# Normalized latent and context attention followed by group-routed mixture of experts

A Trainium2 kernel in raw Bass, and a series of changes to it. Each change is traced through the code, then its result is given.

`Plan` builds one list, `plan.tasks`, by placing tasks in numbered slots according to an estimated load per engine, and every engine walks that list and runs its own share of each task. Attention goes through 16 blocks of (batch, query half, head pair); each step computes `scores` into `ps_s`, takes the exponential on ScalarE into `probs`, and accumulates `values` in `ps_o`. Side work such as projections, key preparation, maxima and expert choice rotates through the three `ps_u` banks in the order of `units`, and Pool scatters the chosen rows to expert slots in DRAM. The weights of the first 39 experts are loaded by sync into memory that attention no longer uses, in three groups counted by `w_early0` to `w_early2`. Semaphore counts, most of them derived from the plan, order the engines and transfers.

## The inputs

The reference program's inputs, by name, type and shape:

~~~text
x: float32 [4, 1024, 256]
ctx_768: float32 [4, 77, 192]
mask_BxS2_bk0: bool [4, 77]
L0_xattn_ln_x_g: float32 [192]
L0_xattn_ln_x_b: float32 [192]
L0_xattn_ln_l_g: float32 [256]
L0_xattn_ln_l_b: float32 [256]
L0_xattn_qn_g: float32 [64]
L0_xattn_kn_g: float32 [64]
L0_xattn_Wq: float32 [256, 256]
L0_xattn_Wkv: float32 [512, 192]
L0_xattn_Wlkv: float32 [512, 256]
L0_xattn_Wo: float32 [256, 256]
L0_xattn_bo: float32 [256]
L0_ffn_gate_w: float32 [64, 256]
L0_ffn_gate_bias: float32 [64]
L0_ffn_w_gate: float32 [64, 256, 128]
L0_ffn_w_up: float32 [64, 256, 128]
L0_ffn_w_down: float32 [64, 128, 256]
~~~

## The kernel

This version passes the check below. Parts that the changes do not touch are left out, as marked.

~~~python
from contextlib import ExitStack
import numpy as np
import concourse.bass as bass
from concourse import mybir
F32 = mybir.dt.float32
F32R = mybir.dt.float32r
BF16 = mybir.dt.bfloat16
U32 = mybir.dt.uint32
I32 = mybir.dt.int32
U8 = mybir.dt.uint8
ALU = mybir.AluOpType
ACT = mybir.ActivationFunctionType
AX = mybir.AxisListType
P = 128
B, S, D = 4, 1024, 256
NCTX, DCTX = 77, 192
H, DH = 4, 64
PR = H // 2
TPB = S // P
QT = 4
QW = QT * P
NKT = TPB + 1
NCP = NCTX + 1
NK = S + NCP
VW = DH + 1
VP = 3 * DH
NSC = 3
E, TOPK, G, TG, CAP = 64, 8, 8, 4, 256
EG = E // G
I = 128
ROUTE_SCALE = 2.5
NTOK = B * S
DUMP = CAP
ROW = D + 1 + E
LN_EPS = 1e-5
RMS_EPS = 1e-8
BIG = 1e30
MAGIC = 0x5F3759DF
SIDE = 3
RING = 8
JOIN_PARTS = 8
W_FREE = (16, 22, 39)
W_BUFS = W_FREE[-1]
NPR = 3
KEY_PAIRS = (NKT + 1) // 2
def key_order(b):
    return (0, 1, 2, 3, 4, 5, 6, 7, TPB) if b == 0 else (4, 5, 6, 7, 0, 1, 2, 3, TPB)
COST = {"z": {"act": 0.6}, "ln_turn": {"pe": 0.25, "act": 0.95}, "qk": {"pe": 1.75, "act": 1.2},
        "v": {"pe": 0.9, "act": 0.4, "dve": 0.7}, "rs": {"dve": 0.7}, "norm": {"pool": 1.8}, "norm_q": {"pool": 1.5},
        "hi": {"act": 1.7}, "lo": {"pool": 1.3}, "ql": {"pool": 1.8}, "q_turn": {"pe": 0.45, "act": 0.6},
        "k_turn": {"pe": 0.45, "act": 0.6}, "kv_done": {}, "stats": {"dve": 0.9}, "x_next": {},
        "max": {"pe": 0.45, "dve": 1.4}, "max_ctx": {"pe": 0.6, "dve": 0.5}, "neg": {"dve": 0.4},
        "qb": {"pe": 0.9, "act": 1.2}, "residual": {"pool": 3.2}, "proj": {"pe": 0.9, "dve": 1.1}, "store": {},
        "hn_scale": {"dve": 0.7}, "hn": {"act": 0.6}, "hn_turn": {"pe": 0.25, "act": 0.4},
        "logits": {"pe": 0.45, "act": 0.25}, "gates": {"dve": 0.9}, "group_sums": {"dve": 2.2}, "groups": {"dve": 0.9},
        "group_ids": {"dve": 0.9}, "mask_groups": {"dve": 1.2}, "bar_groups": {"dve": 0.9}, "best": {"dve": 0.9},
        "replace": {"dve": 1.2}, "chosen": {"dve": 0.8}, "count": {"dve": 0.8}, "pos": {"pe": 0.6, "dve": 0.9},
        "slots": {"dve": 1.5}, "slot_ids": {"dve": 0.4}, "weights": {"dve": 1.2}, "scale_weights": {"dve": 1.0},
        "scat": {"pool": 1.2}, "scale": {"dve": 1.3}, "lag": {}}
SCORES, VALUES, COPIES = {"pe": 0.95, "act": 1.2}, {"pe": 1.75}, {"act": 2.4}
SLOT = 2.4
STATS_PIECES = 9
CHOICE = ("gates", "group_sums", "groups", "group_ids", "mask_groups", "bar_groups", "best", "replace", "chosen",
          "count", "pos", "slots", "slot_ids", "weights", "scale_weights")
ROUTING = ("proj", "store", "hn_scale", "hn", "residual", "hn_turn", "logits", *CHOICE)
FILLS = 4
HALF_SCATTERS = 16 * QT * TOPK
PHASE = 2 * NKT * PR
KEY_PACE = 4
ROOM = 1
START = -60
HALVES = ((0, QT // 2), (QT // 2, QT))
def passes_of(blk):
    b, x, pr = blk
    return HALVES if b == B - 1 and pr == PR - 1 else ((0, QT),)
class Plan:
    def __init__(self):
        self.tasks, self.units, self.steps, self.blocks, self.passes = [], [], [], [], []
        self.slots, self.load, self.at, self.newest, self.routed = {}, {}, {}, {}, []
        order = [(b, x, pr) for b in range(B) for x in range(2) for pr in range(PR)]
        n_slots = PHASE * 2 * B
        steps, value_slot = [], []
        for n, blk in enumerate(order):
            split = passes_of(blk)
            for i, part in enumerate(split):
                steps += [(*blk, kt, *part) for kt in range(NKT)]
                if len(split) == 1:
                    value_slot += [2 * NKT * n + 2 * kt + 1 for kt in range(NKT)]
                else:
                    value_slot += [2 * NKT * n + NKT * i + kt for kt in range(NKT)]
            for g in range(2 * NKT * n, 2 * NKT * (n + 1)):
                if len(split) == 1:
                    self.fill(g, SCORES if g % 2 == 0 else VALUES)
                else:
                    self.fill(g, {e: (SCORES.get(e, 0.0) + VALUES.get(e, 0.0)) / 2 for e in ("pe", "act")})
            self.fill(2 * NKT * (n + 1) - 1, COPIES)
        self.keys(0, START, START, 3)
        self.maxima((0, 0, 0), START, -3)
        for n, blk in enumerate(order):
            split = passes_of(blk)
            for i, (q0, q1) in enumerate(split):
                self.scales(blk, 2 * NKT * n + 2 * NKT * (i + 1) // len(split), q0, q1)
        self.put(("residual", 0, 0), 0)
        for b in range(B):
            a = 2 * PHASE * b
            for n, blk in enumerate([(b, 0, 1), (b, 1, 0), (b, 1, 1)]):
                self.maxima(blk, a + 2 * NKT * n, a + 2 * NKT * (n + 1) - 4)
            if b + 1 < B:
                self.stats(b + 1, a - 10 if b else a)
                self.keys(b + 1, a, a + PHASE, KEY_PACE)
                self.maxima((b + 1, 0, 0), a + PHASE + 2 * NKT, a + 2 * PHASE - 4)
            for x in range(2):
                if (b, x) != (0, 0) and (b, x) != (B - 1, 1):
                    self.route((b, 0) if x else (b - 1, 1), a + PHASE * x + 4, 0, QT)
        for x in range(2):
            for i, (q0, q1) in enumerate(HALVES):
                self.route((B - 1, x), 2 * PHASE * (B - 1) + PHASE * (x + 1) + NKT * (i - 1), q0, q1)
        for g in range(START, 0):
            for t in self.slots.get(g, ()):
                self.add(*t)
        self.add("scores", *steps[0])
        n = 0
        for g in range(n_slots):
            done = value_slot[n] == g
            if (not done or value_slot[n - 1] == g - 1) and n + 1 < len(steps):
                self.add("scores", *steps[n + 1])
            if done:
                self.add("values", *steps[n])
                n += 1
            for t in self.slots.get(g, ()):
                self.add(*t)
            if done and steps[n - 1][3] == NKT - 1:
                self.add("o_copy", *steps[n - 1][:3], *steps[n - 1][4:])
        for g in sorted(self.slots):
            if g >= n_slots:
                for t in self.slots[g]:
                    self.add(*t)
    def fill(self, g, cost):
        for e, c in cost.items():
            at = g
            while c > 0:
                have = self.load.get((e, at), 0.0)
                part = min(c, max(SLOT - have, 0.0))
                self.load[(e, at)] = have + part
                c -= part
                at += 1
    def put(self, t, first, after=(), room=ROOM):
        first = max([first, self.newest.get(t[0], first)] + [self.at[k] + hop for k, hop in after])
        cost = COST[t[0]]
        def over(g):
            return max([0.0] + [self.load.get((e, g), 0.0) + c - SLOT for e, c in cost.items()])
        g = min(range(first, first + room + 1), key=over)
        self.slots.setdefault(g, []).append(t)
        for e, c in cost.items():
            self.load[(e, g)] = self.load.get((e, g), 0.0) + c
        self.at[t] = self.newest[t[0]] = g
        return g
    def chain(self, tasks, first, after=(), pace=0):
        for n, t in enumerate(tasks):
            self.put(t, first + int(pace * n), after)
            nxt = tasks[n + 1][0] if n + 1 < len(tasks) else ""
            hurried = t[1] == B - 1 and t[0] in ROUTING and nxt not in ("hn_turn", "logits", "pos")
            after = [(t, 0 if nxt and (hurried or set(COST[nxt]) == set(COST[t[0]])) else 1)]
        return after
    def scales(self, blk, first, q0, q1):
        self.chain([("scale", *blk, q) for q in range(q0, q1)], first + 1, pace=1)
    def stats(self, b, first):
        self.put(("x_next", b), first, [(("z", b - 1, TPB), 1)])
        self.chain([("stats", b, n) for n in range(STATS_PIECES)], first, [(("x_next", b), 4)])
    def keys(self, b, first, free, pace):
        begin = max(first, self.at[("stats", b, STATS_PIECES - 1)] + 1 if b else first)
        for pair in range(KEY_PAIRS):
            tiles = key_order(b)[2 * pair:2 * pair + 2]
            for j in tiles:
                n = key_order(b).index(j)
                self.put(("z", b, j), begin + int(pace * n), [(("v", b, key_order(b)[n - 2]), 1)] if n >= 2 else [])
                self.put(("ln_turn", b, j), first, [(("z", b, j), 1)])
                read = [(("lo", b, pair - 2), 1), (("ql", b, pair - 2), 1)] if pair >= 2 else []
                self.put(("qk", b, j), first, [(("ln_turn", b, j), 1)] + read)
                self.put(("v", b, j), first, [(("qk", b, j), 1)])
            after = self.chain([("rs", b, pair, n) for n in range(4)], first, [(("v", b, tiles[-1]), 1)])
            after = self.chain([("norm", b, pair)] + ([("norm_q", b, pair)] if pair < KEY_PAIRS - 1 else []), first, after)
            turned = [(("k_turn", b, key_order(b)[2 * pair - 1]), 1), (("ql", b, pair - 1), 1)] if pair else []
            self.put(("hi", b, pair), first, after + turned)
            self.put(("lo", b, pair), first, [(("hi", b, pair), 1)])
            if pair < KEY_PAIRS - 1:
                late = free if tiles[0] < QT else first
                self.put(("ql", b, pair), late, [(("lo", b, pair), 0)])
                for j in tiles:
                    self.put(("q_turn", b, j), late, [(("hi", b, pair), 1)])
            for j in tiles:
                self.put(("k_turn", b, j), first, [(("lo", b, pair), 1)])
        self.put(("kv_done", b), first, [(("k_turn", b, TPB), 1), (("ql", b, KEY_PAIRS - 2), 0)])
    def maxima(self, blk, first, due):
        b, x, pr = blk
        halves = (0, 1) if b == 0 else (1, 0)
        tasks = [("max", b, x, pr, t, half) for half in halves for t in range(QT)]
        tasks += [("max_ctx", b, x, 2 * pr), ("max_ctx", b, x, 2 * pr + 1)]
        if first > 0:
            first = max(first, self.at[("kv_done", b)] + 1)
        pace = max(due - 3 - first, 0) / len(tasks)
        after = [(("neg", *self.last_blk), 1)] if first > 0 else []
        for n, t in enumerate(tasks):
            made = [(("k_turn", b, QT * t[5] + QT - 1 if t[0] == "max" else TPB), 1), (("q_turn", b, QT * x + QT - 1), 1)]
            self.put(t, first + int(pace * n), after + made, 1)
        self.put(("neg", *blk), first, [(tasks[-1], 1), (tasks[-3], 1)], 0)
        self.put(("qb", *blk), first, [(("neg", *blk), 1), (("ql", b, KEY_PAIRS - 2), 1)], 0)
        self.last_blk = blk
    def route(self, half, first, t0, t1):
        b, x = half
        parts = [(t, t + 1) for t in range(t0, t1)] if x and t0 else [(t0, t1)]
        after = self.chain(self.route_tasks(b, x, t0, t1), first, [(("scale", b, x, PR - 1, t1 - 1), 1)])
        for part in parts:
            tasks = [(kind, b, x, *part) for kind in CHOICE]
            self.routed = self.chain(tasks, first, after + self.routed)
            for q in range(*part):
                for k in range(TOPK):
                    n = (q - part[0]) * TOPK + k
                    wait = n // 2 if (b, x) >= (B - 2, 1) else n
                    self.put(("scat", b, x, q, k), self.at[tasks[-1]] + 1 + wait, self.routed, 2)
    def add(self, kind, *args):
        if kind in ("ln_turn", "qk", "v", "q_turn", "k_turn", "max_ctx", "proj", "hn_turn", "logits", "pos"):
            self.units.append((kind, *args))
        if kind in ("max", "qb"):
            self.units += [(kind, *args, i) for i in range(2)]
        if kind == "scores":
            self.steps.append(args)
            if args[3] == 0:
                self.passes.append(args[:3] + args[4:])
                if args[4] == 0:
                    self.blocks.append(args[:3])
        self.tasks.append((kind, *args))
    def route_tasks(self, b, x, t0, t1):
        tiles = range(t0, t1)
        out = [("proj", b, x, t) for t in tiles]
        if t1 == QT:
            out.append(("store", b, x))
        out += [("hn_scale", b, x, n, t0, t1) for n in range(4)]
        out += [("hn", b, x, t) for t in tiles]
        if t1 == QT and (b, x) != (B - 1, 1):
            out.append(("residual", b, 1) if x == 0 else ("residual", b + 1, 0))
        for t in tiles:
            out.append(("hn_turn", b, x, t))
            if t > t0:
                out.append(("logits", b, x, t - 1))
        return out + [("logits", b, x, t1 - 1)]
def build(nc, a, out):
    with ExitStack() as ctx:
        def sem(name):
            return ctx.enter_context(nc.semaphore(name))
        slot_rows = nc.dram_tensor("slot_rows", [E * CAP, ROW], F32).ap()
        odd_sum = nc.dram_tensor("odd_sum", [NTOK + DUMP, D], F32).ap()
        names = ["x_loaded", "ctx_loaded", "wqkv_in", "wkvx_in", "qk_g_in", "misc_in", "mask_loaded", "mask_made",
                 "const_made", "empty_made", "pads_made", "filled", "vec_step", "pool_step", "stats_done", "z_made", "unit_full",
                 "emptied_act", "emptied_vec", "squares_summed", "rs_made", "normed", "hi_made", "lo_made", "ql_made",
                 "kb_copied0", "kb_copied1", "neg_made", "scores_full", "probs_made", "values_done",
                 "o_copied", "o_scaled", "xres_loaded", "xres_based", "x2_stored", "hn_scaled", "hn_made", "sel_made",
                 "slots_made", "rows_made", "scattered0", "scattered1",
                 *[f"w_early{n}" for n in range(3)], *[f"w_loaded{n}" for n in range(W_BUFS)],
# ... lines 260 to 262 left out
def rsqrt(v, link, x, shifted, y, t, pieces=range(4)):
    if 0 in pieces:
        link(v.tensor_scalar(shifted, x.bitcast(U32), 1, None, ALU.logical_shift_right))
        link(v.tensor_scalar(y.bitcast(I32), shifted, -1.0, float(MAGIC), ALU.mult, ALU.add))
    for n in pieces:
        if n > 0:
            link(v.scalar_tensor_tensor(t, y, -0.5, y, ALU.mult, ALU.mult))
            link(v.tensor_tensor(t, t, x, ALU.mult))
            link(v.scalar_tensor_tensor(y, t, 1.5, y, ALU.add, ALU.mult))
def layernorm_stats(v, link, s, m, b, piece):
    eps_v, scale, scale2, half, shifted = (m[n] for n in ("st_v", "ln_s", "st_r", "st_t", "st_i"))
    mean, var = m["mv"][:, :, 0], m["mv"][:, :, 1]
    lat = slice(0, TPB)
# ... lines 276 to 305 left out
def program(nc, a, out, slot_rows, odd_sum, s, ctx):
    def sb(name, shape, dt=F32):
        return ctx.enter_context(nc.sbuf_tensor(name, shape, dt))
    with ExitStack() as first:
        def sb_first(name, shape, dt=F32):
            return first.enter_context(nc.sbuf_tensor(name, shape, dt))
        pool_mem = sb_first("pool", [P, PR * NKT * VP + TPB * D + 4 * 2 * D])
        K = [sb_first("K0", [P, H, NK], F32R), sb_first("K1", [P, H, NK], F32R)]
# ... lines 314 to 348 left out
    V = [pool_mem[:, 0:x_at].rearrange("p (g t d) -> p g t d", g=PR, t=NKT), V1[:]]
# ... lines 350 to 386 left out
    ps_s = ctx.enter_context(nc.psum_tensor("ps_s", [P, NSC, QW], F32))
    ps_o = ctx.enter_context(nc.psum_tensor("ps_o", [P, 2, QW], F32))
    ps_u = ctx.enter_context(nc.psum_tensor("ps_u", [P, SIDE, 512], F32))
    m = locals()
    def parts(t, count, size):
        return [t[:, size * n:size * (n + 1)] for n in range(count)]
    w_at = parts(pool_2, 8, 3 * D) + parts(K0_2, 5, 3 * D) + parts(Q1a_2, 2, 3 * D) + parts(QL1a_2, 1, 3 * D)
    w_at += parts(Q0_2, 2, 3 * D) + parts(QL0_2, 1, 3 * D) + parts(sq_2, 1, 3 * D) + parts(st_2, 2, 3 * D)
    w_at += parts(K1_2, 5, 3 * D) + parts(Kb_2, 5, 3 * D) + parts(probs_2, 4, 3 * D) + parts(Q1b_2, 2, 3 * D)
    w_at += parts(qbT1_2, 1, 3 * D)
    xr = parts(wqkv_2, 2, 2 * ROW) + parts(wkvx_2, 1, 2 * ROW) + parts(rows0_2, 2, 2 * ROW)
    xr += parts(rows1_2, 2, 2 * ROW) + parts(qbT0_2, 1, 2 * ROW)
    xr = [k.rearrange("p (t r) -> p t r", t=2) for k in xr]
    y_out = [k.rearrange("p (t d) -> p t d", t=2) for k in parts(V1_2, 6, 2 * D) + parts(oT_2, 2, 2 * D)]
    xT = [k.rearrange("p (c q) -> p c q", c=2) for k in parts(QL1b_2, 2, 2 * CAP)]
    silu, hid = parts(xres_2, 4, CAP)[0:2], parts(xres_2, 4, CAP)[2:4]
    row_ids = sb("row_ids", [P, RING, 2], U32)
    ps_x, ps_g, ps_y = (k.rearrange("p b (t q) -> p b t q", t=2) for k in (ps_s[:, 0:2], ps_u[:, 0:2], ps_o[:, 0:2]))
    slots_dram = slot_rows.rearrange("(e p t) r -> e p t r", p=P, t=2)
    plan = Plan()
    units, steps, blocks = plan.units, plan.steps, plan.blocks
    unit_no = {u: i for i, u in enumerate(units)}
    step_no = {u: i for i, u in enumerate(steps)}
    block_no = {u: i for i, u in enumerate(blocks)}
    pass_no = {u: i for i, u in enumerate(plan.passes)}
    scaled_no = {(*k[1:3], k[4]): n for n, k in enumerate(t for t in plan.tasks if t[0] == "hn_scale" and t[3] == 3)}
    logit_units = [u for u in units if u[0] == "logits"]
    turn_units = [u for u in units if u[0] == "hn_turn"]
    pos_units = [u for u in units if u[0] == "pos"]
    part_no = {(*u[1:3], q): n for n, u in enumerate(pos_units) for q in range(u[3], u[4])}
    def owner(u):
        return "vec" if u[0] in ("max", "max_ctx", "proj", "pos") else "act"
    emptied = []
    for i, u in enumerate(units):
        emptied.append(sum(owner(w) == owner(u) for w in units[:i + 1]))
    def bank(u):
        return ps_u[:, unit_no[u] % SIDE, :]
    def wait_full(eng, u):
        eng.wait_ge(s["unit_full"], unit_no[u] + 1)
    def wait_empty(eng, u):
        eng.wait_ge(s["emptied_" + owner(u)], emptied[unit_no[u]])
    def wait_pass(eng, blk, q0, q1):
        eng.wait_ge(s["values_done"], NKT * (pass_no[(*blk, q0, q1)] + 1))
    def wait_block(eng, blk):
        wait_pass(eng, blk, *passes_of(blk)[-1])
    def rows_of(j):
        return P if j < TPB else NCTX
    def queries(b, x):
        return (Q0, QL0) if x == 0 else (Q1[b % 2], QL1[b % 2])
    quarters = st[:].rearrange("p c a (g e) d -> p (c a g) (e d)", e=2).rearrange("p k (f d) -> p k f d", f=4)
    def raw_pairs(at):
        return raw[:, at % 2].rearrange("p c a (g e) d -> p (c a g) e d", e=2)
    def made(b, j, each=NKT, of=1):
        return each * b + key_order(b).index(j) // of
    def of_tiles(pair):
        return slice(0, 4 * PR) if pair < KEY_PAIRS - 1 else slice(2 * PR, 3 * PR)
    def ql_count(at):
        return (KEY_PAIRS - 1) * (at // KEY_PAIRS) + min(at % KEY_PAIRS + 1, KEY_PAIRS - 1)
    def keys_of(pair):
        return slice(2 * PR, of_tiles(pair).stop)
    def norms(r, at, pair):
        flat = r[:, at % 2].rearrange("p c a h -> p (c a h)")
        return flat if pair < KEY_PAIRS - 1 else flat[:, 2 * H:3 * H]
# ... lines 450 to 452 left out
    with ExitStack() as inner, nc.Block() as block:
        inner.enter_context(nc.allow_non_contiguous_dma(reason="small constants"))
        @block.sync
        def _(sp):
            def fill_slots(half):
                mine = slice(half * E // 2, (half + 1) * E // 2)
                sp.dma_start(slot_rows.rearrange("(e p t) r -> p e (t r)", p=P, t=2)[:, mine, :],
                             empty.rearrange("p t r -> p (t r)").unsqueeze(1).to_broadcast([P, E // 2, 2 * ROW])
                             ).then_inc(s["filled"], 16)
            def copy_kb(b, pr):
                for h in range(2 * pr, 2 * pr + 2):
                    high = slice(0, DH) if h % 2 == 0 else slice(DH, 2 * DH)
                    sp.dma_start(Kb[0:DH, h, 0:NK].bitcast(F32), K[b % 2][high, h, :].bitcast(F32)
                                 ).then_inc(s[f"kb_copied{pr}"], 16)
# ... lines 467 to 481 left out
            for t in plan.tasks:
                kind = t[0]
                if kind == "kv_done":
# ... lines 485 to 489 left out
                    if b == 0:
                        copy_kb(0, 1)
                elif kind == "o_copy" and t[2:4] == (1, 1):
                    b = t[1]
                    if b + 1 < B:
                        wait_block(sp, t[1:4])
                        copy_kb(b + 1, 1)
                    if b == B - 2:
                        sp.wait_ge(s["z_made"], NKT * B)
                        sp.wait_ge(s["lo_made"], KEY_PAIRS * B)
                        sp.wait_ge(s["ql_made"], (KEY_PAIRS - 1) * B)
                        for e in range(W_FREE[0]):
                            sp.dma_start(w_at[e], a["wexp"][e]).then_inc(s["w_early0"], 16)
                elif kind == "o_copy" and t[1:4] == (B - 1, 0, PR - 1) and t[5] == QT:
                    wait_block(sp, t[1:4])
                    sp.wait_ge(s["squares_summed"], NKT * B)
                    for e in range(W_FREE[0], W_FREE[1]):
                        sp.dma_start(w_at[e], a["wexp"][e]).then_inc(s["w_early1"], 16)
                elif kind == "store":
                    b, x = t[1:]
                    wait_empty(sp, ("proj", b, x, QT - 1))
                    sp.dma_start(out_dram[b][:, QT * x:QT * x + QT, :], xres[:]).then_inc(s["x2_stored"], 16)
                elif kind == "residual":
                    b, x = t[1:]
                    before = 2 * b + x
                    if before:
# ... lines 516 to 518 left out
                elif kind == "x_next":
# ... lines 520 to 523 left out
                    if b == 1:
# ... lines 525 to 527 left out
                        sp.dma_start(odd_sum.rearrange("(p t) d -> p t d", p=P),
                                     rows[1][:, 0:1, 0:D].to_broadcast([P, (NTOK + DUMP) // P, D])
                                     ).then_inc(s["filled"], 16)
            wait_block(sp, (B - 1, 1, PR - 1))
            for e in range(W_FREE[1], W_FREE[2]):
                sp.dma_start(w_at[e], a["wexp"][e]).then_inc(s["w_early2"], 16)
            def load_rows(e):
                sp.dma_start(xr[e % RING], slots_dram[e]).then_inc(s[f"x_in{e % RING}"], 16)
# ... lines 536 to 547 left out
        def _(pool):
            n_pool = 0
            def link(ins):
                nonlocal n_pool
                n_pool += 1
                ins.then_inc(s["pool_step"], 1)
                pool.wait_ge(s["pool_step"], n_pool)
# ... lines 555 to 576 left out
            def scatter(b, x, q, k):
                n = part_no[(b, x, q)]
                if k == 0:
                    pool.wait_ge(s["slots_made"], n + 1)
                    pool.wait_ge(s["rows_made"], n + 1)
                    pool.wait_ge(s["hn_made"], QT * (2 * b + x) + q + 1)
                    pool.wait_ge(s["filled"], 16 * FILLS)
                pool.indirect_dma_start(
                    out=slot_rows, out_offset=bass.IndirectOffsetOnAxis(ap=slot_idx[x][:, q, k:k + 1], axis=0),
                    in_=rows[x][:, q, :], in_offset=None, bounds_check=E * CAP - 1,
                    oob_is_err=False).then_inc(s[f"scattered{x}"], 16)
            for t in plan.tasks:
# ... lines 589 to 618 left out
                elif kind == "ql":
# ... lines 620 to 624 left out
                    if b > x:
                        wait_full(pool, ("qb", b - 1 - x, x, PR - 1, 1))
                    for i in range(2):
                        mine = slice(PR * i, PR * (i + 1))
# ... lines 629 to 660 left out
        def _(pe):
            def free_bank(u):
                if unit_no[u] >= SIDE:
                    wait_empty(pe, units[unit_no[u] - SIDE])
            pe.wait_ge(s["const_made"], 1)
            for t in plan.tasks:
# ... lines 667 to 709 left out
                elif kind == "max":
                    b, x, pr, tile, half = t[1:]
                    if (x, pr) == (0, 0):
                        wait_empty(pe, ("k_turn", b, QT * half + QT - 1))
                        wait_empty(pe, ("q_turn", b, QT - 1))
                    for i in range(2):
# ... lines 716 to 736 left out
                elif kind == "qb":
                    b, x, pr = t[1:]
                    pe.wait_ge(s["neg_made"], 2 * PR * b + PR * x + pr + 1)
                    pe.wait_ge(s["ql_made"], (KEY_PAIRS - 1) * (b + 1))
                    for hh in range(2):
# ... lines 742 to 765 left out
                elif kind == "values":
# ... lines 767 to 769 left out
                    if kt == 0:
                        if n == 0:
                            pe.wait_ge(s["pads_made"], 4)
                        else:
                            pe.wait_ge(s["o_copied"], pass_no[(b, x, pr, q0, q1)])
                    for hh in range(2):
                        pe.wait_ge(s["probs_made"], 2 * n + hh + 1)
# ... lines 777 to 779 left out
                elif kind == "proj":
                    b, x, tile = t[1:]
                    pe.wait_ge(s["o_scaled"], QT * block_no[(b, x, PR - 1)] + tile + 1)
                    if (b, x, tile) == (0, 0, 0):
                        pe.wait_ge(s["misc_in"], 16 * 4)
# ... lines 785 to 794 left out
                elif kind == "logits":
                    n = logit_units.index(t)
                    wait_empty(pe, ("hn_turn",) + t[1:])
                    for c in range(2):
                        i = pe.matmul(bank(t)[:, 0:E], hnT[:, n % 2, c, :], gate[:, c, :],
                                      start=(c == 0), stop=(c == 1))
                    i.then_inc(s["unit_full"], 1)
                elif kind == "pos":
                    n = pos_units.index(t)
                    if n == 0:
                        pe.wait_ge(s["const_made"], 2)
                    pe.wait_ge(s["sel_made"], n + 1)
                    first, end = t[3:]
                    for tile in range(first, end):
# ... lines 809 to 814 left out
            def turn(e):
                pe.wait_ge(s[f"x_in{e % RING}"], 16 * (e // RING + 1))
                if e >= 2:
                    pe.wait_ge(s["turned_copied"], e - 1)
                for k in range(2):
                    for t in range(2):
                        i = pe.transpose(ps_x[:, e % 2, k, t * P:(t + 1) * P], xr[e % RING][:, t, k * P:(k + 1) * P],
                                         ident[:])
                i.then_inc(s["rows_turned"], 1)
# ... lines 824 to 838 left out
            def down(e):
                pe.wait_ge(s["h_made"], e + 1)
                if e >= 2:
                    pe.wait_ge(s["y_made"], e - 1)
                for t in range(2):
                    i = pe.matmul(ps_y[:, e % 2, t, :], hid[e % 2][:, t * P:(t + 1) * P],
                                  w_at[e % W_BUFS][:, 4 * I:4 * I + D], start=True, stop=True)
                i.then_inc(s["y_full"], 1)
# ... lines 847 to 856 left out
        def _(act):
            for t in plan.tasks:
# ... lines 859 to 900 left out
                elif kind == "v":
                    b, j = t[1:]
                    rj = rows_of(j)
                    if j == key_order(b)[0] and b >= 2:
                        wait_block(act, (b - 2, 1, PR - 1))
                    v_pairs = V[b % 2].rearrange("p g t (k d) -> p g t k d", d=DH)
                    act.activation(v_pairs[0:rj, :, j, 0:3:2, :], bank(t)[0:rj, 0:D].rearrange(
                        "p (g k d) -> p g k d", g=PR, k=2), ACT.Copy).then_inc(s["emptied_act"], 1)
                elif kind == "hi":
                    b, pair = t[1:]
# ... lines 911 to 920 left out
                elif kind == "q_turn":
# ... lines 922 to 924 left out
                    if b and j == 0:
                        wait_block(act, (b - 1, 0, PR - 1))
                    act.activation(dst[:, :, at * P:(at + 1) * P], bank(t).rearrange("p (h q) -> p h q", h=H), ACT.Copy
                                   ).then_inc(s["emptied_act"], 1)
# ... lines 929 to 934 left out
                elif kind == "qb":
                    b, x, pr = t[1:]
                    n = block_no[(b, x, pr)]
                    if n >= 2:
                        wait_block(act, blocks[n - 2])
                    for hh in range(2):
                        wait_full(act, (*t, hh))
                        act.activation(qbT[n % 2][:, hh, :], bank((*t, hh))[0:VW, :], ACT.Copy
                                       ).then_inc(s["emptied_act"], 1)
                elif kind == "scores":
                    b, x, pr, kt, q0, q1 = t[1:]
                    n, mine = step_no[t[1:]], slice(P * q0, P * q1)
                    if n >= NPR:
                        act.wait_ge(s["values_done"], n - NPR + 1)
                    if b == 0 and kt == TPB:
                        act.wait_ge(s["mask_made"], 1)
                    rk = rows_of(kt)
                    for hh in range(2):
                        u = 2 * n + hh
                        act.wait_ge(s["scores_full"], u + 1)
                        if kt < TPB:
                            act.activation(probs[:, n % NPR, hh, mine], ps_s[:, u % NSC, mine], ACT.Exp
                                           ).then_inc(s["probs_made"], 1)
                        else:
                            act.activation(probs[0:rk, n % NPR, hh, mine], ps_s[0:rk, u % NSC, mine], ACT.Exp,
                                           bias=mask_bias[:, b:b + 1]).then_inc(s["probs_made"], 1)
                elif kind == "o_copy":
                    b, x, pr, q0, q1 = t[1:]
                    n, mine = block_no[t[1:4]], slice(P * q0, P * q1)
                    wait_pass(act, t[1:4], q0, q1)
                    if pr == 0 and n:
                        wait_full(act, ("proj", *blocks[n - 1][:2], QT - 1))
                    if n:
                        act.wait_ge(s["o_scaled"], QT * n)
                    for hh in range(2):
                        own, other = slice(DH * hh, DH * (hh + 1)), slice(DH * (1 - hh), DH * (2 - hh))
                        act.activation(oT[own, pr, mine], ps_o[own, hh, mine], ACT.Copy)
                        i = act.activation(den[own, mine], ps_o[other, hh, mine], ACT.Copy)
                    i.then_inc(s["o_copied"], 1)
                elif kind == "hn":
                    b, x, tile = t[1:]
                    if (b, x, tile) in scaled_no:
                        act.wait_ge(s["hn_scaled"], scaled_no[(b, x, tile)] + 1)
                    if tile == 0:
                        if b == 0:
                            act.wait_ge(s["filled"], 16 * FILLS)
                        else:
                            act.wait_ge(s[f"scattered{x}"], HALF_SCATTERS * b)
                    act.activation(rows[x][:, tile, 0:D], xres[:, tile, :], ACT.Identity,
                                   scale=c_y[:, tile:tile + 1], bias=c_nb[:, tile:tile + 1]).then_inc(s["hn_made"], 1)
                elif kind == "hn_turn":
                    n = turn_units.index(t)
                    if n >= 2:
                        wait_full(act, logit_units[n - 2])
                    act.activation(hnT[:, n % 2, :, :], bank(t)[:, 0:2 * P].rearrange("p (c q) -> p c q", c=2),
                                   ACT.Copy).then_inc(s["emptied_act"], 1)
                elif kind == "logits":
                    b, x, tile = t[1:]
                    if tile == 0 and 2 * b + x:
                        act.wait_ge(s["sel_made"], sum(u[1:3] < (b, x) for u in pos_units))
                    act.activation(th[:, tile, :], bank(t)[:, 0:E], ACT.Tanh, scale=0.5
                                   ).then_inc(s["emptied_act"], 1)
            def copy(e):
                act.wait_ge(s["rows_turned"], e + 1)
                if e >= 2:
                    act.wait_ge(s["gate_up"], e - 1)
                act.activation(xT[e % 2], ps_x[:, e % 2, :, :], ACT.Copy).then_inc(s["turned_copied"], 1)
            def gate_of(e):
                act.wait_ge(s["gate_up"], e + 1)
                if e >= 2:
                    act.wait_ge(s["h_made"], e - 1)
                act.activation(silu[e % 2], ps_g[:, e % 2, 0, :], ACT.Silu).then_inc(s["silu_made"], 1)
# ... lines 1007 to 1014 left out
        def _(v):
            n_vec = 0
            def link(ins):
                nonlocal n_vec
                n_vec += 1
                ins.then_inc(s["vec_step"], 1)
                v.wait_ge(s["vec_step"], n_vec)
# ... lines 1022 to 1037 left out
            for t in plan.tasks:
# ... lines 1039 to 1102 left out
                elif kind == "hn_scale":
# ... lines 1104 to 1109 left out
                    if piece == 3:
                        v.scalar_tensor_tensor(c_nb[:, t0:t1], mvC[:, t0:t1, 0], -1.0, c_y[:, t0:t1], ALU.mult, ALU.mult
                                               ).then_inc(s["hn_scaled"], 1)
                elif kind == "gates":
                    n_part += 1
                    wait_empty(v, ("logits", b, x, tiles.stop - 1))
                    link(v.tensor_scalar(sc_, th[:, tiles, :], 1.0, 0.5, ALU.add, ALU.mult))
                    link(v.tensor_tensor(sfc_, sc_, gate_bias[:].unsqueeze(1).to_broadcast([P, n_tiles, E]), ALU.add))
# ... lines 1118 to 1166 left out
                elif kind == "count":
                    for q in range(*t[3:]):
                        i = v.tensor_tensor(carry[:, q + 1, :], carry[:, q, :], selb[:, q, :], ALU.add)
                        if q < tiles.stop - 1:
                            link(i)
                    i.then_inc(s["sel_made"], 1)
                elif kind == "pos":
                    if n_part == 1:
# ... lines 1175 to 1179 left out
                elif kind == "slots":
                    wait_empty(v, ("pos", *t[1:]))
                    v.wait_ge(s["sel_made"], n_part)
                    if tiles.stop == QT:
                        link(v.tensor_copy(carry[:, 0, :], carry[:, QT, :]))
# ... lines 1185 to 1207 left out
            def hidden(e):
                v.wait_ge(s["silu_made"], e + 1)
                if e >= 2:
                    v.wait_ge(s["y_full"], e - 1)
                v.tensor_tensor(hid[e % 2], silu[e % 2], ps_g[:, e % 2, 1, :], ALU.mult).then_inc(s["h_made"], 1)
            def weigh(e):
                r = e % RING
                v.wait_ge(s["y_full"], e + 1)
                if e >= RING:
                    v.wait_ge(s[f"added{e % 2}"], 32 * ((e - RING) // 2 + 1))
                for t in range(2):
                    v.tensor_scalar(y_out[r][:, t, :], ps_y[:, e % 2, t, :], xr[r][:, t, D + 1 + e:D + 2 + e], None, ALU.mult)
                v.tensor_copy(row_ids[:, r, :].unsqueeze(2), xr[r][:, :, D:D + 1]).then_inc(s["y_made"], 1)
# ... lines 1221 to 1225 left out
def kernel(x, ctx_768, mask_BxS2_bk0, L0_xattn_ln_x_g, L0_xattn_ln_x_b, L0_xattn_ln_l_g, L0_xattn_ln_l_b,
# ... lines 1227 to 1230 left out
    def chunks(wt, rows):
        return wt.reshape(-1, rows, wt.shape[-1]).transpose(1, 0, 2)
# ... lines 1233 to 1256 left out
    for name, value in data.items():
        arrays[f"in_{name}"] = np.ascontiguousarray(value)
        aps[name] = nc.dram_tensor(f"in_{name}", value.shape, mybir.dt.from_np(value.dtype),
                                   kind="ExternalInput").ap()
    out = nc.dram_tensor("out_rows", (NTOK + DUMP, D), F32, kind="ExternalOutput").ap()
# ... lines 1262 to 1265 left out
~~~

## The check

Each version is built for the chip and then run in the instruction-level simulator with its race detector on. The run must end, and the outputs must be finite and agree with the reference within bounds. A version can fail by a data race (a PSUM bank conflict among them), a semaphore race, a deadlock, NaN or inf, wrong values, a read of memory that it has not written, or a refusal by the build. The simulator fills memory that was never written with NaN and refuses most reads of bytes that still belong to an earlier tile.

## Change 1, to the kernel above

~~~diff
--- before.py
+++ after.py
@@ -158,9 +158,7 @@
     def chain(self, tasks, first, after=(), pace=0):
         for n, t in enumerate(tasks):
             self.put(t, first + int(pace * n), after)
-            nxt = tasks[n + 1][0] if n + 1 < len(tasks) else ""
-            hurried = t[1] == B - 1 and t[0] in ROUTING and nxt not in ("hn_turn", "logits", "pos")
-            after = [(t, 0 if nxt and (hurried or set(COST[nxt]) == set(COST[t[0]])) else 1)]
+            after = [(t, 0 if n + 1 < len(tasks) and set(COST[tasks[n + 1][0]]) == set(COST[t[0]]) else 1)]
         return after
     def scales(self, blk, first, q0, q1):
         self.chain([("scale", *blk, q) for q in range(q0, q1)], first + 1, pace=1)
~~~

The change drops the `hurried` case from `chain`, so the last batch's routing tasks are spaced by the same rule as all other chained tasks. Two things are to be checked: whether every wait in the resulting task order can be met by work that its own engine does not hold back, and whether each `ps_u` bank, rotated in the order of `units`, is emptied before its next matmul.

Every engine walks the one list `plan.tasks`. In `chain` a hop is 0 or 1, `put` appends within a slot, and `newest` keeps each kind in order, so a routing task stays behind its predecessor; the longer hops move batch 3's routing later. Outside the chains, `o_copy` of (3, 1, 0), in slot 269, waits for `proj` (3, 0, 3). The scales of (3, 0, 1) end in slot 254, so that `proj` lands by 257. `residual` (3, 1) lands by 268, and `proj` (3, 1, 0) starts in 282 or later. `count` of (3, 0, 2, 4) falls before 280, and `logits` (3, 1, 0) in 285 or later. The awaited work stands earlier in the list.

`add` appends to `units` in the same walk. `free_bank` waits for the unit `SIDE` = 3 places earlier, and `emptied` counts per `owner` from that same list. The Trainium skill's PSUM page says ScalarE and VectorE queues are strict FIFO and matmuls complete in program order, so a count names the same unit for producer and consumer in any order. Each bank is emptied before its next matmul.

Verdict: it passes the check.

Result: the version passed the check.

## Change 2, to the kernel above

~~~diff
--- before.py
+++ after.py
@@ -500,7 +500,7 @@
                         sp.wait_ge(s["ql_made"], (KEY_PAIRS - 1) * B)
                         for e in range(W_FREE[0]):
                             sp.dma_start(w_at[e], a["wexp"][e]).then_inc(s["w_early0"], 16)
-                elif kind == "o_copy" and t[1:4] == (B - 1, 0, PR - 1) and t[5] == QT:
+                elif kind == "o_copy" and t[1:4] == (B - 1, 0, PR - 1):
                     wait_block(sp, t[1:4])
                     sp.wait_ge(s["squares_summed"], NKT * B)
                     for e in range(W_FREE[0], W_FREE[1]):
~~~

The change removes the test `t[5] == QT` from the sync branch that loads experts `W_FREE[0]` to `W_FREE[1]`. Two things are to be checked: whether `wait_block` at each matching `o_copy` holds back no sync transfer that the block itself needs, and whether each `w_at[e]` in the range is written by one transfer, so that `w_early1` reaches its awaited count only with the data landed.

`passes_of` splits (3, 0, 1) into (0, 2) and (2, 4), so the plan holds two of its `o_copy` tasks, in slots 242 and 251. Both now match. At either one `wait_block` takes the last pass, number 14, and waits for `values_done` at 9 * 15 = 135. Between the two slots sync has no other task: `residual` (3, 0) is placed by 239, and `store` (3, 0) follows scales in 254. The early wait therefore holds back no transfer the block needs.

Each match starts experts 16 to 21, so `w_at[16]`, the first part of `Q0_2`, is written by two transfers, as are the other five. Before the second set sync waits only for `values_done` 135 and `squares_summed` 36, both already met; it does not wait on `w_early1` there. The Trainium skill's DMA page says a later HWDGE write may finish before an earlier one, so the two writes are unordered.

Both carry the same bytes, so their order alone would not spoil the weights on a chip. The counting could: six loads gave 96, twelve give 192, and 96 can mix both sets before all of the first has landed.

Verdict: it fails with a data race.

Result: the version failed with a data race.

~~~text
RaceCondition: Single-core race (core 0)
WRITE(again3) without proper synchronization with prior op WRITE(again3) that updates w_early1 to 16, but this WRITE only waited on w_early1 >= 0. Both are SDMA packets (numbered per (queue, engine) ring, over the whole run, in the order their producers registered them): prior is packets on HWDGE queue of SP (qSPDynamicHW) engines 0,1,2,3,4,5,6,7,8,9,10,11,12,13,14,15 (#70 on engine 0); current is packets on HWDGE queue of SP (qSPDynamicHW) engines 0,1,2,3,4,5,6,7,8,9,10,11,12,13,14,15 (#76 on engine 0): same ring (engine 0), but no packet from #70 up to (not including) #76 carries DMB or WB,  [cut]
[cut]
~~~

## Change 3, to the kernel above

~~~diff
--- before.py
+++ after.py
@@ -973,8 +973,9 @@
                     i.then_inc(s["o_copied"], 1)
                 elif kind == "hn":
                     b, x, tile = t[1:]
-                    if (b, x, tile) in scaled_no:
-                        act.wait_ge(s["hn_scaled"], scaled_no[(b, x, tile)] + 1)
+                    part = [q0 for q0, q1 in passes_of((b, x, PR - 1))]
+                    if tile in part:
+                        act.wait_ge(s["hn_scaled"], 2 * b + x + 1 + part.index(tile))
                     if tile == 0:
                         if b == 0:
                             act.wait_ge(s["filled"], 16 * FILLS)
@@ -991,7 +992,7 @@
                 elif kind == "logits":
                     b, x, tile = t[1:]
                     if tile == 0 and 2 * b + x:
-                        act.wait_ge(s["sel_made"], sum(u[1:3] < (b, x) for u in pos_units))
+                        act.wait_ge(s["sel_made"], 2 * b + x)
                     act.activation(th[:, tile, :], bank(t)[:, 0:E], ACT.Tanh, scale=0.5
                                    ).then_inc(s["emptied_act"], 1)
             def copy(e):
~~~

The change computes the counts awaited on `hn_scaled` and `sel_made` from `b`, `x` and `passes_of` instead of from the plan's tasks and `pos_units`. Two things are to be checked: whether the `hn_scaled` count before each `hn` includes the `hn_scale` that writes that tile's `c_y` and `c_nb`, and whether the `sel_made` count before `logits` covers all earlier reads of `th`.

`passes_of` splits both (3, 0, 1) and (3, 1, 1), and `route` runs two chains for each half of batch 3. Batches 0 to 2 give six increments of `hn_scaled`, (3, 0) the seventh and eighth, (3, 1) the ninth and tenth. For (3, 0) the formula gives 7 and 8. For (3, 1) tile 0 it gives 2 * 3 + 1 + 1 + 0 = 8, which the second chain of (3, 0) already reaches.

The other wait of that `hn`, `scattered1` at 512 * 3 = 1536, counts scatters of earlier batches. `proj` (3, 1, 0) is emptied by the vector engine into `xres`, the buffer `store` sends out after `wait_empty` on `proj`, and its `hn_scale` writes `c_nb`. Both come after increment 8. ScalarE can read `xres[:, 0, :]`, `c_y` and `c_nb` while that half's `proj` is still to write: a race.

`sel_made` is short too. Eight `count` tasks precede (3, 1), but the wait is 7, which leaves out the part whose `gates` reads `th` tiles 2 and 3. `hn` precedes `logits` in `route_tasks`, so the `xres` fault is met first.

Verdict: it fails with a data race.

Result: the version failed with a data race.

~~~text
RaceCondition: Single-core race (core 0)
READ(xres) without proper synchronization with prior op WRITE(xres) which is DVE instruction #1565, but this READ is only synchronized with DVE instructions through #1564.
Prior Instruction I-12419 : DVE TensorTensor wait:S[xres_based]>=29 out=[dt.float32@xres_set:[[1024, 128], [1, 256]]] in=[dt.float32@xres_set:[[1024, 128], [1, 256]], dt.float32@ps_u_set:[[1536, 128], [1, 256]]] op=AluOpType.add  update:S[emptied_vec]++1
Current Instruction I-8963 : ACT Activation wait:S[scattered1]>=1536 out=[dt.float32@rows1_set:[[1284, 128], [1, 256]]] in=[dt.float32@xres_set:[[1024, 128], [1, 256]], dt.float32@c_nb_set:[[4, 128], [1, 1]], dt.float32@c_y_set:[[4, 128], [1, 1]], 0] func=ActivationFunctionType.Identity  update:S[hn_made]++1
~~~
